# A change to a kernel

A Trainium2 kernel in raw Bass. Each change is traced through the code before it is run; then its result is given, and at the end why.

## The inputs

From the reference program:

~~~python
kernel_name = 'mk_conv_seq_d2_conv_nchw512_r4_e050a8'
~~~

The reference program's inputs, by name, type and shape:

~~~text
x: float32 [2, 128, 32, 32]
L0_conv_bn1_g: float32 [128]
L0_conv_bn1_b: float32 [128]
L0_conv_bn2_g: float32 [128]
L0_conv_bn2_b: float32 [128]
L0_conv_qw: float32 [8, 16, 16]
L0_conv_kw: float32 [8, 16, 16]
L0_conv_vw: float32 [8, 16, 16]
L0_conv_out_w: float32 [128, 128]
L0_conv_out_b: float32 [128]
L0_conv_off_dw_w: float32 [16, 1, 6, 6]
L0_conv_off_dw_b: float32 [16]
L0_conv_off_pw_w: float32 [2, 16]
L0_conv_cpb_w1: float32 [2, 32]
L0_conv_cpb_b1: float32 [32]
L0_conv_cpb_w2: float32 [32, 32]
L0_conv_cpb_b2: float32 [32]
L0_conv_cpb_w3: float32 [32, 1]
L0_conv_cpb_b3: float32 [1]
L0_conv_mlp_w1: float32 [512, 128]
L0_conv_mlp_b1: float32 [512]
L0_conv_mlp_w2: float32 [128, 512]
L0_conv_mlp_b2: float32 [128]
L1_conv_bn1_g: float32 [128]
L1_conv_bn1_b: float32 [128]
L1_conv_bn2_g: float32 [128]
L1_conv_bn2_b: float32 [128]
L1_conv_qw: float32 [8, 16, 16]
L1_conv_kw: float32 [8, 16, 16]
L1_conv_vw: float32 [8, 16, 16]
L1_conv_out_w: float32 [128, 128]
L1_conv_out_b: float32 [128]
L1_conv_off_dw_w: float32 [16, 1, 6, 6]
L1_conv_off_dw_b: float32 [16]
L1_conv_off_pw_w: float32 [2, 16]
L1_conv_cpb_w1: float32 [2, 32]
L1_conv_cpb_b1: float32 [32]
L1_conv_cpb_w2: float32 [32, 32]
L1_conv_cpb_b2: float32 [32]
L1_conv_cpb_w3: float32 [32, 1]
L1_conv_cpb_b3: float32 [1]
L1_conv_mlp_w1: float32 [512, 128]
L1_conv_mlp_b1: float32 [512]
L1_conv_mlp_w2: float32 [128, 512]
L1_conv_mlp_b2: float32 [128]
~~~

## The kernel

This version passes the check below. Parts that the changes do not touch are left out, as marked.

~~~python
from contextlib import ExitStack
import numpy as np
import concourse.bass as bass
from concourse import mybir
F32 = mybir.dt.float32
F32R = mybir.dt.float32r
BF16 = mybir.dt.bfloat16
ALU = mybir.AluOpType
ACT = mybir.ActivationFunctionType
AX_X = mybir.AxisListType.X
LAYERS, B, C, H, W = 2, 2, 128, 32, 32
G, DH = 8, 16
HW = H * W
KS, DF = 6, 4
HD = WD = 8
NKV = HD * WD
HID = 32
FF = 4 * C
OFF_SCALE = 4.0
EPS = 1e-05
PAD = H + 2
SEGS = LAYERS * B
PAIRS = G // 2
UNITS = SEGS * PAIRS
ROWS = CT = 4
STRIDES = 8
PHASES = 2 * UNITS
UNIT_STEPS = 2 * STRIDES
SEG_STEPS = PAIRS * UNIT_STEPS
ALL_STEPS = SEGS * SEG_STEPS
HALF = HW // 2
CHUNKS = HW // 128
MLP_PARTS = FF // 128
UPS = MLP_PARTS // 2
H1_BUFS = 3
H2_BUFS = 2
RING = 3
PRODUCTS = ((0, 0), (0, 1), (0, 2), (1, 0), (1, 1), (2, 0))
FY_ROWS = len(PRODUCTS) * CT
BIAS_ROWS = (FY_ROWS, FY_ROWS + 1, FY_ROWS + 2)
VEC = ["bn1_g", "bn1_b", "bn2_g", "bn2_b", "out_b", "mlp_b2", "dw_b", "w1x", "w1y", "b1", "b3"]
# ... lines 42 to 47 left out
WCOLS = _at
MLP_AT = COLS["mlp_w1"][0]
EARLY = COLS["qw"][1]
CONST, _at = {}, 0
for _name, _n in [("ident", 128), ("gridq", W), ("gridkv", 2), ("neg_x", 1), ("neg_y", CHUNKS), ("ones", 32), ("own", 2),
                  ("part", 3), ("is_bias", 1), ("own_key", 128)]:
    CONST[_name] = (_at, _at + _n)
    _at += _n
CCOLS = _at
BEFORE_SLOTS = {
# ... lines 58 to 68 left out
AFTER_SLOTS = {
# ... lines 70 to 73 left out
SOFTMAX_SLOTS = {("pe", "scores_t"): 2, ("dve", "score_max"): 4, ("pool", "widen_max"): 3,
                 ("pe", "max_off"): 4, ("act", "exp"): 4}
TERMS_SLOT = 12
PROLOGUE = {
# ... lines 78 to 82 left out
LATE_SLOTS = {("dve", "hat_products", 0): 2, ("dve", "hat_products", 1): 2,
              ("pe", "sample", 0): 3, ("dve", "sample_out", 0): 4, ("pe", "keys_values", 0): 5,
              ("act", "keys_values_out", 0): 5}
LAST = 2 * SEGS - 1
PART = HALF // 2
TAIL_SLOTS = {
# ... lines 89 to 94 left out
QK_STRIDE = 6
def plan():
    at = {e: {} for e in ("pe", "act", "dve", "pool")}
    parts = {}
    for (engine, stage, part) in list(BEFORE_SLOTS) + list(AFTER_SLOTS):
        parts[engine, stage] = max(parts.get((engine, stage), 0), part + 1)
    def put(engine, step, stage, n):
        at[engine].setdefault(step, []).append((stage, n))
# ... lines 103 to 121 left out
    for seg in range(1, SEGS):
# ... lines 123 to 125 left out
PLAN = plan()
LAST_STEP = max(max(at) for at in PLAN.values())
RELEASES = {"up_last": MLP_PARTS, "spread": 2, "keys_values": 5, "attend": 2, "mlp_up": 2}
RING_STAGES = ("u_rows", "q", "image_t", "offset", "spread", "sample", "keys_values", "scores_t", "attend",
               "project", "mlp_up", "mlp_down", "up_last")
def ring():
    free = list(range(RING))
    place, filled, emptied = {}, [0] * RING, [0] * RING
    def fill(stage, n):
        pair = free.pop(0)
        before = emptied[pair]
        filled[pair] += 1
        emptied[pair] += RELEASES.get(stage, 1)
        place[stage, n] = (pair, filled[pair], before, emptied[pair])
        return pair
    second = None
    for step in range(-1, LAST_STEP + 1):
        first = fill("z", 2 * step) if 0 <= step < ALL_STEPS else None
        behind, second = second, fill("z", 2 * step + 1) if 0 <= step < ALL_STEPS else None
        free += [pair for pair in (behind, first) if pair is not None]
        for stage, n in PLAN["pe"].get(step, []):
            if (stage, n) == ("attend", LAST):
# ... lines 148 to 153 left out
PLACE = ring()
def build(nc, x_in, consts, weights, x_out, features_dram, fy_dram, reciprocals_dram):
    with ExitStack() as ctx:
        def sb(name, shape, dt=F32):
            return ctx.enter_context(nc.sbuf_tensor(name, shape, dt))
        def ps(name, n):
            return ctx.enter_context(nc.psum_tensor(name, [128, n], F32))
        def sem(name):
            return ctx.enter_context(nc.semaphore(name))
        const = sb("const", [128, CCOLS])
        wts = [sb(f"wts{l}", [128, WCOLS]) for l in range(LAYERS)]
        x = [sb(f"x{b}", [128, HW]) for b in range(B)]
        scale = sb("scale", [128, LAYERS, 2])
        work = sb("work", [128, HW])
        xn = xn2 = attended = work
        qpad = [sb(f"qpad{p}", [128, PAD, PAD]) for p in range(2)]
        image_t = sb("image_t", [128, CHUNKS, C])
        conv_prod = sb("conv_prod", [128, NKV, KS * KS])
        conv = sb("conv", [128, NKV])
        conv_act = sb("conv_act", [128, NKV])
        tanh = sb("tanh", [128, 2, PAIRS])
        coord = sb("coord", [128, 4, 2 * PAIRS])
        pos = sb("pos", [128, 2 * PAIRS, W])
        pos_log = pos_abs = sb("pos_abs", [128, 2 * PAIRS, W])
        feat = pos_sign = sb("pos_sign", [128, 2 * PAIRS, W])
        fy_part = [sb(f"fy_part{s}", [128, PAIRS, W], BF16) for s in range(3)]
        fy_rest = sb("fy_rest", [128, PAIRS, W])
        hat_x = sb("hat_x", [128, 512])
        big = sb("big", [128, MLP_PARTS * HW])
        mlp_h = big[:].rearrange("p (c n) -> p c n", n=HW)
        hat_y = big[:].rearrange("p (k n) -> p k n", k=CHUNKS)
        bilinear = hat_y
        att_sum = sb("att_sum", [128, HW])
        att_den = sb("att_den", [128, HW])
        packed_sums = sb("packed_sums", [128, G * HALF // 128])
        key_y = work[:, 0:512]
        sampled = sb("sampled", [128, 2, NKV])
        keys_t = [sb(f"keys_t{p}", [128, PAIRS, 128]) for p in range(2)]
        values = [sb(f"values{p}", [128, C]) for p in range(2)]
        hxy = [sb(f"hxy{p}", [128, 2, CT, STRIDES, W]) for p in range(2)]
        hx, hy = [hxy[p][:, 0] for p in range(2)], [hxy[p][:, 1] for p in range(2)]
        fy = [sb(f"fy{p}", [128, STRIDES, PAIRS, H], BF16) for p in range(2)]
        h1 = [sb(f"h1_{k}", [128, CT, HALF]) for k in range(H1_BUFS)]
        h2 = [[sb(f"h2_{j}{k}", [128, ROWS // 2, HALF]) for k in range(H2_BUFS)] for j in range(2)]
        w1y_of_key = sb("w1y_of_key", [128, 128])
        u_full = sb("u_full", [128, 128])
        u_rest = sb("u_rest", [128, 128])
        u_part = [sb(f"u_part{s}", [128, 128], BF16) for s in range(3)]
        u_rows = [sb(f"u_rows{l}", [128, 128], BF16) for l in range(LAYERS)]
        neg_max = [sb(f"neg_max{k}", [128, CHUNKS]) for k in range(2)]
        neg_max_wide = sb("neg_max_wide", [128, CHUNKS, NKV], F32R)
        ident_r = sb("ident_r", [128, 128], F32R)
        probs = sb("probs", [128, PAIRS, HW])
        pairs = [ps(f"pair{k}", HW) for k in range(RING)]
        scores = [ps(f"scores{k}", HALF) for k in range(2)]
        const_loaded = sem("const_loaded")
        x_loaded = [sem(f"x_loaded{b}") for b in range(B)]
        early_loaded = [sem(f"early_loaded{l}") for l in range(LAYERS)]
        late_loaded = [sem(f"late_loaded{l}") for l in range(LAYERS)]
        setup_done = sem("setup_done")
        borders_zeroed = sem("borders_zeroed")
        ones_set = sem("ones_set")
        ones_stored = sem("ones_stored")
        xn_ready = sem("xn_ready")
        conv_multiplied = [sem(f"conv_multiplied{k}") for k in range(2)]
        conv_ready = sem("conv_ready")
        gelu_ready = sem("gelu_ready")
        pos_ready = sem("pos_ready")
        logs_ready = sem("logs_ready")
        feat_ready = sem("feat_ready")
        feat_stored = sem("feat_stored")
        fy_ready = sem("fy_ready")
        fy_stored = sem("fy_stored")
        hats_ready = sem("hats_ready")
        hat_x_ready = sem("hat_x_ready")
        bilinear_ready = [sem(f"bilinear_ready{k}") for k in range(2)]
        distances_ready = sem("distances_ready")
        feat_loaded = [sem(f"feat_loaded{p}") for p in range(2)]
        fy_loaded = sem("fy_loaded")
        terms_ready = sem("terms_ready")
        w1y_ready = sem("w1y_ready")
        u_ready = sem("u_ready")
        pair_filled = [sem(f"pair_filled{k}") for k in range(RING)]
        pair_emptied = [sem(f"pair_emptied{k}") for k in range(RING)]
        h1_ready = sem("h1_ready")
        h1_used = sem("h1_used")
        bias_added = sem("bias_added")
        qk_added = sem("qk_added")
        scores_copied = sem("scores_copied")
        max_widened = sem("max_widened")
        max_taken_off = sem("max_taken_off")
        exp_ready = sem("exp_ready")
        sums_packed = sem("sums_packed")
        reciprocal_ready = sem("reciprocal_ready")
        reciprocals_stored = sem("reciprocals_stored")
        reciprocals_spread = sem("reciprocals_spread")
        attended_ready = sem("attended_ready")
        x1_ready = sem("x1_ready")
        xn2_ready = sem("xn2_ready")
        last_sums_ready = sem("last_sums_ready")
        last_inverted = sem("last_inverted")
        last_projected = sem("last_projected")
        last_xn2_ready = sem("last_xn2_ready")
        last_up = sem("last_up")
        last_down = sem("last_down")
        last_out_ready = sem("last_out_ready")
        out_stored = sem("out_stored")
        dve_order = sem("dve_order")
        act_order = sem("act_order")
        def w(l, name):
            a, b = COLS[name]
            return wts[l][:, a:b]
        def cst(name):
            a, b = CONST[name]
            return const[:, a:b]
        def bank(h):
            return slice(HALF * h, HALF * (h + 1))
        def last(part):
            return slice(HALF + PART * part, HALF + PART * (part + 1))
        def part_of(part):
            return slice(PART * part, PART * (part + 1))
        def pair_of(stage, n):
            return pairs[PLACE[stage, n][0]]
        def wait_filled(engine, stage, n):
            pair, filled, _, _ = PLACE[stage, n]
            engine.wait_ge(pair_filled[pair], filled)
        def wait_emptied(engine, stage, n):
            pair, _, _, emptied = PLACE[stage, n]
            engine.wait_ge(pair_emptied[pair], emptied)
        def conv_product(engine, seg, oy):
            q = qpad[seg % 2][:]
            taps = w(seg // B, "dw_w").rearrange("p (a k) -> p a k", a=1).broadcast_to([128, WD, KS * KS])\
                .rearrange("p o (a b) -> p o a b", a=KS)
            window = bass.AP(tensor=q.tensor, offset=q.offset + DF * oy * PAD,
                             ap=[q.ap[0], [DF, WD], [PAD, KS], [1, KS]])
            out = conv_prod[:, WD * oy:WD * (oy + 1)].rearrange("p o (a b) -> p o a b", a=KS)
            return engine.tensor_tensor(out, window, taps, ALU.mult)
        block = ctx.enter_context(nc.Block())
        @block.sync
        def _(sp):
# ... lines 294 to 307 left out
            def store_features(seg):
                sp.wait_ge(feat_ready, seg + 1)
                sp.dma_start(features_dram[seg].rearrange("c u k q -> k (c u) q"), feat[:]).then_inc(feat_stored, 16)
            def store_fy(seg, parts):
                for k, (part, _) in enumerate(PRODUCTS):
                    if part in parts:
                        sp.wait_ge(fy_ready, 3 * seg + part + 1)
                        sp.dma_start(fy_dram[seg, k], fy_part[part][:].rearrange("p u q -> p (u q)")).then_inc(fy_stored, 16)
# ... lines 316 to 329 left out
            def load_fy(seg):
                sp.wait_ge(fy_stored, 16 * len(PRODUCTS) * (seg + 1))
                sp.wait_ge(ones_stored, 16)
                if seg >= 2:
                    wait_filled(sp, "z", 2 * SEG_STEPS * (seg - 1) - 1)
                n = STRIDES * PAIRS * H
                f = fy_dram[seg]
                for r in range(ROWS):
                    src = bass.AP(tensor=f.tensor, offset=f.offset + CT * n * r, ap=[[ROWS * CT * n, 8], [n, CT], [1, n]])
                    sp.dma_start(fy[seg % 2][32 * r:32 * (r + 1)].rearrange("p t u q -> p (t u q)"), src)\
                        .then_inc(fy_loaded, 16)
            def store_out(half):
                b, h = half // 2 % B, half % 2
                wait_emptied(sp, "mlp_down", half)
                sp.dma_start(x_out[b][:, bank(h)], x[b][:, bank(h)]).then_inc(out_stored, 16)
# ... lines 345 to 374 left out
            sp.wait_ge(out_stored, 16 * (2 * B + 1))
        @block.gpsimd
        def _(pool):
            def widen_max(phase):
                wait_emptied(pool, "scores_t", phase)
                if phase:
                    pool.wait_ge(max_taken_off, phase)
                pool.tensor_copy(neg_max_wide[:], neg_max[phase % 2][:].unsqueeze(2).broadcast_to([128, CHUNKS, NKV]))\
                    .then_inc(max_widened, 1)
            stages = {"widen_max": widen_max}
            for p in range(2):
                pool.memset(qpad[p][:], 0.0).then_inc(borders_zeroed, 1)
            pool.memset(fy[0][:], 1.0).then_inc(ones_set, 1)
            for g in range(LAST_STEP + 1):
                for name, n in PLAN["pool"].get(g, []):
                    stages[name](n)
        @block.scalar
        def _(act):
            def relu2(g, j):
                wait_filled(act, "z", 2 * g + j)
                if g >= H2_BUFS:
                    act.wait_ge(bias_added, g - H2_BUFS + 1 + j)
                emptied("z", 2 * g + j, act.activation(h2[j][g % H2_BUFS][:].rearrange("p r n -> p (r n)"),
                                                       pair_of("z", 2 * g + j)[:], ACT.Relu))
            def copy_scores(phase):
                unit, h = phase // 2, phase % 2
                seg = unit // PAIRS
                act.wait_ge(bias_added, STRIDES * (phase + 1) + 1)
                act.wait_ge(qk_added, phase + 1)
                if seg:
                    wait_filled(act, "attend", 2 * (seg - 1) + h)
                act.activation(probs[:, unit % PAIRS, bank(h)], scores[phase % 2][:], ACT.Identity, bias=w(seg // B, "b3"))\
                    .then_inc(scores_copied, 1)
            def ordered(ins):
                ordered.n += 1
                ins.then_inc(act_order, 1)
                act.wait_ge(act_order, ordered.n)
            ordered.n = 0
            def emptied(stage, n, ins):
                ins.then_inc(pair_emptied[PLACE[stage, n][0]], 1)
            def q_out(seg):
                if seg < 2:
                    act.wait_ge(borders_zeroed, 2)
                wait_filled(act, "q", seg)
                inner = qpad[seg % 2][:, 1:H + 1, 1:W + 1]
                emptied("q", seg, act.activation(inner, pair_of("q", seg)[:].rearrange("p (y x) -> p y x", y=H), ACT.Copy))
            def image_t_out(seg):
                wait_filled(act, "image_t", seg)
                emptied("image_t", seg, act.activation(image_t[:].rearrange("p k c -> p (k c)"), pair_of("image_t", seg)[:],
                                                       ACT.Copy))
            def conv_gelu(seg):
                act.wait_ge(conv_ready, 2 * (seg + 1))
                act.activation(conv_act[:], conv[:], ACT.Gelu, bias=w(seg // B, "dw_b")).then_inc(gelu_ready, 1)
            def offset_tanh(seg):
                wait_filled(act, "offset", seg)
                emptied("offset", seg, act.activation(tanh[:].rearrange("p c u -> p (c u)"),
                                                      pair_of("offset", seg)[:, 0:2 * PAIRS], ACT.Tanh))
            def features(seg):
                act.wait_ge(pos_ready, seg + 1)
                ordered(act.activation(pos_abs[:], pos[:], ACT.Abs))
                if seg:
                    act.wait_ge(feat_stored, 16 * seg)
                    act.wait_ge(fy_ready, 3 * seg)
                act.activation(pos_sign[:], pos[:], ACT.Sign).then_inc(logs_ready, 1)
                act.activation(pos_log[:], pos_abs[:], ACT.Ln, bias=1.0).then_inc(logs_ready, 1)
            def spread_out(seg):
                wait_filled(act, "spread", seg)
                here = pair_of("spread", seg)
                emptied("spread", seg, act.activation(hat_x[:], here[:, bank(0)], ACT.Abs, bias=cst("neg_x")))
                emptied("spread", seg, act.activation(key_y, here[:, bank(1)], ACT.Copy))
            def distances(n):
                wait_emptied(act, "spread", n // 4)
                for k in (2 * (n % 4), 2 * (n % 4) + 1):
                    act.activation(hat_y[:, k], key_y, ACT.Abs, bias=cst("neg_y")[:, k:k + 1]).then_inc(distances_ready, 1)
            def attend_out(half):
                wait_filled(act, "attend", half)
                here, h = pair_of("attend", half), half % 2
                emptied("attend", half, act.activation(att_den[:, bank(h)], here[:, bank(0)], ACT.Copy))
                emptied("attend", half, act.activation(att_sum[:, bank(h)], here[:, bank(1)], ACT.Copy))
            def keys_values_out(seg):
                wait_filled(act, "keys_values", seg)
                here = pair_of("keys_values", seg)
                for u in range(PAIRS):
                    rows = slice(32 * u, 32 * (u + 1))
                    emptied("keys_values", seg, act.activation(keys_t[seg % 2][rows, u], here[rows, 0:128], ACT.Copy,
                                                               scale=DH ** -0.5))
                emptied("keys_values", seg, act.activation(values[seg % 2][:], here[:, HALF:HALF + C], ACT.Copy))
            def exp(phase):
                unit, h = phase // 2, phase % 2
                act.wait_ge(max_taken_off, phase + 1)
                act.activation(probs[:, unit % PAIRS, bank(h)], scores[phase % 2][:], ACT.Exp, bias=w(unit // PAIRS // B, "b3"))\
                    .then_inc(exp_ready, 1)
            def mlp_gelu(n):
                half, part = n // UPS, n % UPS
                wait_filled(act, "mlp_up", n)
                for k in range(2):
                    c = 2 * part + k
                    emptied("mlp_up", n, act.activation(mlp_h[:, c, bank(half % 2)], pair_of("mlp_up", n)[:, bank(k)], ACT.Gelu,
                                                        bias=w(half // 2 // B, "mlp_b1")[:, c:c + 1]))
            def gelu_last(part):
                for c in range(MLP_PARTS):
                    act.wait_ge(last_up, MLP_PARTS * part + c // 2 * 2 + 2)
                    emptied("up_last", part, act.activation(mlp_h[:, c, last(part)], pair_of("up_last", part)[:, PART * c:PART * (c + 1)],
                                                            ACT.Gelu, bias=w(LAYERS - 1, "mlp_b1")[:, c:c + 1]))
            stages = {"q_out": q_out, "gelu_last": gelu_last, "image_t_out": image_t_out, "conv_gelu": conv_gelu,
                      "offset_tanh": offset_tanh, "features": features, "spread_out": spread_out,
                      "distances": distances, "attend_out": attend_out,
                      "keys_values_out": keys_values_out, "exp": exp,
                      "mlp_gelu": mlp_gelu}
            act.wait_ge(setup_done, 1)
            ordered(act.activation(conv_act[:, 0:1], keys_t[0][:, 0, 0:1], ACT.Gelu))
            act.wait_ge(const_loaded, 16)
            act.wait_ge(early_loaded[0], 16)
            for name, n in PLAN["act"][-1]:
                stages[name](n)
            for g in range(LAST_STEP + 1):
                if g == SEG_STEPS // 2:
                    act.wait_ge(early_loaded[1], 16)
                if 1 <= g <= ALL_STEPS:
                    relu2(g - 1, 1)
                if g < ALL_STEPS:
                    relu2(g, 0)
                if g > STRIDES and g % STRIDES == 1 and g <= ALL_STEPS + 1:
                    copy_scores(g // STRIDES - 1)
                for name, n in PLAN["act"].get(g, []):
                    stages[name](n)
        @block.vector
        def _(dve):
            def ordered(ins):
                ordered.n += 1
                ins.then_inc(dve_order, 1)
                dve.wait_ge(dve_order, ordered.n)
            ordered.n = 0
            def emptied(stage, n, ins):
                ins.then_inc(pair_emptied[PLACE[stage, n][0]], 1)
            def first_layer(g):
                unit, h, t = g // UNIT_STEPS, g // STRIDES % 2, g % STRIDES
                if g >= H1_BUFS:
                    dve.wait_ge(h1_used, g - H1_BUFS + 1)
                if g % UNIT_STEPS == 0:
                    dve.wait_ge(terms_ready, 2 * (unit + 1))
                ys = slice(H // 2 * h, H // 2 * (h + 1))
                dve.tensor_tensor(h1[g % H1_BUFS][:].rearrange("p c (y x) -> p c y x", x=W),
                                  hx[unit % 2][:, :, t].unsqueeze(2).broadcast_to([128, CT, H // 2, W]),
                                  hy[unit % 2][:, :, t, ys].unsqueeze(3).broadcast_to([128, CT, H // 2, W]), ALU.max)\
                    .then_inc(h1_ready, 1)
            def norm1(seg):
                l, b = seg // B, seg % B
                if seg < B:
                    dve.wait_ge(x_loaded[b], 16)
                else:
                    for h in range(2):
                        wait_emptied(dve, "mlp_down", 2 * (seg - B) + h)
                if seg:
                    dve.wait_ge(distances_ready, CHUNKS * seg)
                dve.tensor_scalar(xn[:], x[b][:], scale[:, l, 0:1], w(l, "bn1_b"), ALU.mult, ALU.add)\
                    .then_inc(xn_ready, 1)
            def conv_products(n):
                seg, part = n // 2, n % 2
                wait_emptied(dve, "q", seg)
                for oy in range(HD // 2 * part, HD // 2 * (part + 1)):
                    conv_product(dve, seg, oy).then_inc(conv_multiplied[part], 1)
            def conv_sum(n):
                seg, part = n // 2, n % 2
                dve.wait_ge(conv_multiplied[part], HD // 2 * (seg + 1))
                if seg >= 1:
                    dve.wait_ge(gelu_ready, seg)
                s = slice(NKV // 2 * part, NKV // 2 * (part + 1))
                dve.tensor_reduce(conv[:, s], conv_prod[:, s], AX_X, ALU.add).then_inc(conv_ready, 1)
            def positions(seg):
                wait_emptied(dve, "offset", seg)
                if seg >= 1:
                    wait_filled(dve, "spread", seg - 1)
                    dve.wait_ge(logs_ready, 2 * seg)
                for xy in range(2):
                    ordered(dve.tensor_scalar(coord[:, 0, PAIRS * xy:PAIRS * (xy + 1)], tanh[:, xy], OFF_SCALE,
                                              cst("gridkv")[:, xy:xy + 1], ALU.mult, ALU.add))
                ordered(dve.tensor_scalar(coord[:, 1], coord[:, 0], 2.0, 1.0 / (HD - 1), ALU.mult, ALU.mult))
                ordered(dve.tensor_scalar(coord[:, 2], coord[:, 1], -1.0, None, ALU.add))
                ordered(dve.tensor_scalar(coord[:, 1], coord[:, 2], 1.0, W / 2.0, ALU.add, ALU.mult))
                ordered(dve.tensor_scalar(coord[:, 3], coord[:, 1], -0.5, None, ALU.add))
                dve.tensor_tensor(pos[:], cst("gridq").unsqueeze(1).broadcast_to([128, 2 * PAIRS, W]),
                                  coord[:, 2].unsqueeze(2).broadcast_to([128, 2 * PAIRS, W]), ALU.subtract)\
                    .then_inc(pos_ready, 1)
            def features_sign(seg):
                dve.wait_ge(logs_ready, 2 * (seg + 1))
                dve.tensor_tensor(feat[:], pos_sign[:], pos_log[:], ALU.mult).then_inc(feat_ready, 1)
                dve.wait_ge(feat_ready, seg + 1)
                if seg:
                    dve.wait_ge(fy_stored, 16 * len(PRODUCTS) * seg)
                y = feat[:, PAIRS:2 * PAIRS]
                dve.tensor_copy(fy_part[0][:], y).then_inc(fy_ready, 1)
                dve.wait_ge(fy_ready, 3 * seg + 1)
                ordered(dve.tensor_tensor(fy_rest[:], y, fy_part[0][:], ALU.subtract))
                dve.tensor_copy(fy_part[1][:], fy_rest[:]).then_inc(fy_ready, 1)
                dve.wait_ge(fy_ready, 3 * seg + 2)
                dve.tensor_tensor(fy_part[2][:], fy_rest[:], fy_part[1][:], ALU.subtract).then_inc(fy_ready, 1)
            def w1y_rows(l):
                dve.wait_ge(late_loaded[l], 16)
                if l:
                    wait_filled(dve, "u_rows", l - 1)
                dve.tensor_scalar(w1y_of_key[:], cst("own_key"), w(l, "w1y"), None, ALU.mult).then_inc(w1y_ready, 1)
            def fy_weights(l):
                wait_filled(dve, "u_rows", l)
                ins = dve.scalar_tensor_tensor(out=u_full[:], in0=w(l, "b2_row"), scalar=cst("is_bias"),
                                               in1=pair_of("u_rows", l)[:, 0:128], op0=ALU.mult, op1=ALU.add)
                emptied("u_rows", l, ins)
                wait_emptied(dve, "u_rows", l)
                ordered(dve.tensor_copy(u_part[0][:], u_full[:]))
                ordered(dve.tensor_tensor(u_rest[:], u_full[:], u_part[0][:], ALU.subtract))
                ordered(dve.tensor_copy(u_part[1][:], u_rest[:]))
                ordered(dve.tensor_tensor(u_part[2][:], u_rest[:], u_part[1][:], ALU.subtract))
                ordered(dve.tensor_scalar(u_full[:], u_part[0][:], cst("part")[:, 0:1], None, ALU.mult))
                ordered(dve.scalar_tensor_tensor(out=u_rest[:], in0=u_part[1][:], scalar=cst("part")[:, 1:2], in1=u_full[:],
                                                 op0=ALU.mult, op1=ALU.add))
                dve.scalar_tensor_tensor(out=u_rows[l][:], in0=u_part[2][:], scalar=cst("part")[:, 2:3], in1=u_rest[:],
                                         op0=ALU.mult, op1=ALU.add).then_inc(u_ready, 1)
                if l == 0:
                    w1y_rows(1)
            def hats(n):
                dve.wait_ge(distances_ready, CHUNKS // 2 * (n + 1))
                if n % 2 == 0:
                    dve.tensor_scalar(hat_x[:], hat_x[:], 1.0, 1.0, ALU.min, ALU.subtract).then_inc(hat_x_ready, 1)
                    dve.wait_ge(hat_x_ready, n // 2 + 1)
                y = hat_y[:, 4 * (n % 2):4 * (n % 2) + 4]
                dve.tensor_scalar(y, y, 1.0, 1.0, ALU.min, ALU.subtract).then_inc(hats_ready, 1)
            def hat_products(n):
                seg, part = n // 2, n % 2
                dve.wait_ge(hats_ready, 2 * seg + 1 + part)
                for k in range(CHUNKS // 2 * part, CHUNKS // 2 * (part + 1)):
                    dve.tensor_tensor(bilinear[:, k], hat_y[:, k], hat_x[:], ALU.mult).then_inc(bilinear_ready[part], 1)
            def sample_out(seg):
                wait_filled(dve, "sample", seg)
                if seg >= 1:
                    wait_filled(dve, "keys_values", seg - 1)
                emptied("sample", seg, dve.tensor_tensor(
                    sampled[:], pair_of("sample", seg)[:, 0:128].rearrange("p (h k) -> p h k", h=2),
                    cst("own").unsqueeze(2).broadcast_to([128, 2, NKV]), ALU.mult))
            def hidden_terms(unit):
                l, p = unit // PAIRS // B, unit % 2
                dve.wait_ge(feat_loaded[p], 16 * ROWS * (unit // 2 + 1))
                dve.tensor_scalar(hx[p], hx[p], w(l, "w1x"), w(l, "b1"), ALU.mult, ALU.add).then_inc(terms_ready, 1)
                dve.tensor_scalar(hy[p], hy[p], w(l, "w1y"), -1.0, ALU.mult, ALU.mult).then_inc(terms_ready, 1)
            def score_max(phase):
                wait_filled(dve, "scores_t", phase)
                if phase >= 2:
                    dve.wait_ge(max_widened, phase - 1)
                emptied("scores_t", phase, dve.tensor_reduce(
                    neg_max[phase % 2][:], pair_of("scores_t", phase)[:, 0:HALF].rearrange("p (n j) -> p n j", j=NKV), AX_X,
                    ALU.max, negate=True))
            def reciprocal(half):
                dve.wait_ge(sums_packed, 16 * (half + 1))
                dve.reciprocal(packed_sums[:], packed_sums[:]).then_inc(reciprocal_ready, 1)
            def divide(half):
                here = bank(half % 2)
                dve.wait_ge(reciprocals_spread, 16 * (half + 1))
                wait_emptied(dve, "attend", half)
                if half // 2 + 1 < SEGS:
                    dve.wait_ge(distances_ready, CHUNKS * (half // 2 + 2))
                dve.tensor_tensor(attended[:, here], att_sum[:, here], att_den[:, here], ALU.mult).then_inc(attended_ready, 1)
            def residual1(half):
                l, b, here = half // 2 // B, half // 2 % B, bank(half % 2)
                wait_filled(dve, "project", half)
                emptied("project", half, dve.scalar_tensor_tensor(
                    out=x[b][:, here], in0=pair_of("project", half)[:, 0:HALF], scalar=w(l, "out_b"), in1=x[b][:, here],
                    op0=ALU.add, op1=ALU.add))
                wait_emptied(dve, "project", half)
                dve.tensor_scalar(xn2[:, here], x[b][:, here], scale[:, l, 1:2], w(l, "bn2_b"), ALU.mult, ALU.add)\
                    .then_inc(xn2_ready, 1)
            def residual2(half):
                l, b, here = half // 2 // B, half // 2 % B, bank(half % 2)
                wait_filled(dve, "mlp_down", half)
                emptied("mlp_down", half, dve.scalar_tensor_tensor(
                    out=x[b][:, here], in0=pair_of("mlp_down", half)[:, 0:HALF], scalar=w(l, "mlp_b2"), in1=x[b][:, here],
                    op0=ALU.add, op1=ALU.add))
            def invert_last(part):
                here = pair_of("attend", LAST)
                dve.wait_ge(last_sums_ready, 1)
                dve.reciprocal(att_den[:, last(part)], here[:, part_of(part)]).then_inc(last_inverted, 1)
                dve.wait_ge(last_inverted, part + 1)
                wait_filled(dve, "attend", LAST)
                emptied("attend", LAST, dve.tensor_tensor(attended[:, last(part)], here[:, last(part)], att_den[:, last(part)],
                                                          ALU.mult))
            def residual1_last(part):
                dve.wait_ge(last_projected, part + 1)
                here = x[B - 1][:, last(part)]
                ordered(dve.scalar_tensor_tensor(out=here, in0=scores[part][:, 0:PART], scalar=w(LAYERS - 1, "out_b"),
                                                 in1=here, op0=ALU.add, op1=ALU.add))
                dve.tensor_scalar(xn2[:, last(part)], here, scale[:, LAYERS - 1, 1:2], w(LAYERS - 1, "bn2_b"), ALU.mult, ALU.add)\
                    .then_inc(last_xn2_ready, 1)
            def residual2_last(part):
                dve.wait_ge(last_down, part + 1)
                here = x[B - 1][:, last(part)]
                dve.scalar_tensor_tensor(out=here, in0=scores[part][:, 0:PART], scalar=w(LAYERS - 1, "mlp_b2"),
                                         in1=here, op0=ALU.add, op1=ALU.add).then_inc(last_out_ready, 1)
            def set_up(l):
                dve.wait_ge(early_loaded[l], 16)
                for k, name in ((0, "bn1_g"), (1, "bn2_g")):
                    ordered(dve.tensor_scalar(scale[:, l, k:k + 1], w(l, name), float(1.0 / np.sqrt(1.0 + EPS)), None,
                                              ALU.mult))
            stages = {"norm1": norm1, "conv_sum": conv_sum, "positions": positions, "fy_weights": fy_weights,
                      "features_sign": features_sign, "hats": hats, "w1y_rows": w1y_rows, "conv_products": conv_products,
# ... lines 677 to 679 left out
                      "residual1_last": residual1_last, "residual2_last": residual2_last}
            ordered(dve.memset(keys_t[0][:], 0.0))
            dve.memset(keys_t[1][:], 0.0).then_inc(setup_done, 1)
            dve.wait_ge(const_loaded, 16)
            ordered(dve.tensor_copy(ident_r[:], cst("ident")))
            set_up(0)
            for name, n in PLAN["dve"][-1]:
# ... lines 687 to 694 left out
        def _(pe):
            def key_rows(r):
                return slice(32 * r, 32 * (r + 1))
            def z_of(g, r):
                return pair_of("z", 2 * g + r // 2)[:, bank(r % 2)]
            def correction(g, r, **flags):
                unit, h, t = g // UNIT_STEPS, g // STRIDES % 2, g % STRIDES
                y = fy[unit // PAIRS % 2][key_rows(r), t, unit % PAIRS, H // 2 * h:H // 2 * (h + 1)]
                return pe.matmul(z_of(g, r), u_rows[unit // PAIRS // B][key_rows(r)],
                                 y.unsqueeze(2).broadcast_to([32, H // 2, W]), **flags)
            def corrections(g):
                if g:
                    correction(g - 1, 2, start=False, stop=True)
                    filled("z", 2 * (g - 1) + 1, correction(g - 1, 3, start=False, stop=True))
                if g < ALL_STEPS:
                    unit = g // UNIT_STEPS
                    if g % UNIT_STEPS == 0:
                        pe.wait_ge(fy_loaded, 16 * ROWS * (unit // PAIRS + 1))
                        pe.wait_ge(u_ready, unit // PAIRS // B + 1)
                    turn("z", 2 * g)
                    correction(g, 0, start=True, stop=False)
                    correction(g, 1, start=True, stop=False)
            def layer2(g):
                l = g // UNIT_STEPS // PAIRS // B
                turn("z", 2 * g + 1)
                pe.wait_ge(h1_ready, g + 1)
                for r in range(ROWS):
                    for c in range(CT):
                        ins = pe.matmul(z_of(g, r)[32 * c:32 * (c + 1)], w(l, "w2")[key_rows(r), key_rows(r)],
                                        h1[g % H1_BUFS][key_rows(r), c], start=r >= 2, stop=r < 2)
                    if r == 1:
                        filled("z", 2 * g, ins)
                ins.then_inc(h1_used, 1)
            def layer3(g):
                for step, rows in ((g - 1, (0, 1)), (g - 2, (2, 3))):
                    if not 0 <= step < ALL_STEPS:
                        continue
                    phase, t = step // STRIDES, step % STRIDES
                    l = step // (SEG_STEPS * B)
                    if t == 0 and phase >= 2:
                        pe.wait_ge(exp_ready, phase - 1)
                    wait_emptied(pe, "z", 2 * step + rows[0] // 2)
                    for r in rows:
                        ins = pe.matmul(scores[phase % 2][32 * r:32 * (r + 1)], w(l, "w3")[:, 32 * t:32 * (t + 1)],
                                        h2[rows[0] // 2][step % H2_BUFS][:, r % 2], start=t == 0, stop=t == STRIDES - 1,
                                        skip_group_check=True)
                ins.then_inc(bias_added, 1)
            def queries_keys(phase):
                unit, h = phase // 2, phase % 2
                seg, u = unit // PAIRS, unit % PAIRS
                wait_emptied(pe, "keys_values", seg)
                for c in range(CT):
                    k = slice(32 * c, 32 * (c + 1))
                    ins = pe.matmul(scores[phase % 2][k], keys_t[seg % 2][:, u, k],
                                    qpad[seg % 2][:, 1 + H // 2 * h:1 + H // 2 * (h + 1), 1:W + 1],
                                    start=False, stop=False, skip_group_check=True)
                ins.then_inc(qk_added, 1)
            def turn(stage, n):
                pair, _, before, _ = PLACE[stage, n]
                if before:
                    pe.wait_ge(pair_emptied[pair], before)
            def filled(stage, n, ins):
                ins.then_inc(pair_filled[PLACE[stage, n][0]], 1)
            def u_of_layer(l):
                pe.wait_ge(late_loaded[l], 16)
                pe.wait_ge(w1y_ready, l + 1)
                turn("u_rows", l)
                filled("u_rows", l, pe.matmul(pair_of("u_rows", l)[:, 0:128], w1y_of_key[:], w(l, "w2"), start=True, stop=True))
            def q(seg):
                pe.wait_ge(xn_ready, seg + 1)
                turn("q", seg)
                for h in range(2):
                    ins = pe.matmul(pair_of("q", seg)[:, bank(h)], w(seg // B, "qw"), xn[:, bank(h)], start=True, stop=True)
                filled("q", seg, ins)
            def image_transpose(seg):
                turn("image_t", seg)
                for k in range(CHUNKS):
                    s = slice(128 * k, 128 * (k + 1))
                    ins = pe.transpose(pair_of("image_t", seg)[:, s], xn[:, s], cst("ident"))
                filled("image_t", seg, ins)
            def offset(seg):
                pe.wait_ge(gelu_ready, seg + 1)
                turn("offset", seg)
                pw = w(seg // B, "pw").rearrange("p (h n) -> p h n", h=2)
                for h in range(2):
                    ins = pe.matmul(pair_of("offset", seg)[NKV * h:NKV * (h + 1), 0:2 * PAIRS], conv_act[:], pw[:, h],
                                    start=True, stop=True)
                filled("offset", seg, ins)
            def spread(seg):
                pe.wait_ge(pos_ready, seg + 1)
                turn("spread", seg)
                for n in range(2 * PAIRS):
                    ins = pe.matmul(pair_of("spread", seg)[:, 128 * n:128 * (n + 1)],
                                    coord[:, 3, n:n + 1].broadcast_to([128, 128]), cst("ident"), start=True, stop=True)
                filled("spread", seg, ins)
            def sample(seg):
                wait_emptied(pe, "image_t", seg)
                for k in range(2):
                    pe.wait_ge(bilinear_ready[k], 4 * (seg + 1))
                turn("sample", seg)
                for k in range(CHUNKS):
                    for u in range(PAIRS):
                        ins = pe.matmul(pair_of("sample", seg)[32 * u:32 * (u + 1), 0:128],
                                        image_t[:, k, 32 * u:32 * (u + 1)],
                                        bilinear[:, k, 128 * u:128 * (u + 1)], start=k == 0, stop=k == CHUNKS - 1)
                filled("sample", seg, ins)
            def keys_values(seg):
                wait_emptied(pe, "sample", seg)
                turn("keys_values", seg)
                s = sampled[:].rearrange("p h k -> p (h k)")
                here = pair_of("keys_values", seg)
                pe.matmul(here[:, 0:128], w(seg // B, "kw"), s, start=True, stop=True)
                filled("keys_values", seg, pe.matmul(here[:, HALF:HALF + C], s, w(seg // B, "vw"), start=True, stop=True))
            def scores_transpose(phase):
                unit, h = phase // 2, phase % 2
                pe.wait_ge(scores_copied, phase + 1)
                turn("scores_t", phase)
                for k in range(CHUNKS // 2):
                    s = slice(128 * k, 128 * (k + 1))
                    ins = pe.transpose(pair_of("scores_t", phase)[:, s], probs[:, unit % PAIRS, bank(h)][:, s], cst("ident"))
                filled("scores_t", phase, ins)
            def max_off(phase):
                pe.wait_ge(max_widened, phase + 1)
                for k in range(CHUNKS // 2):
                    ins = pe.matmul(scores[phase % 2][:, 128 * k:128 * (k + 1)],
                                    neg_max_wide[:, 2 * k:2 * (k + 1)].rearrange("p n j -> p (n j)"),
                                    ident_r[:], start=False, stop=True, skip_group_check=True)
                ins.then_inc(max_taken_off, 1)
            def attend(half):
                seg, h = half // 2, half % 2
                pe.wait_ge(exp_ready, 2 * PAIRS * (seg + 1) - 1 + h)
                turn("attend", half)
                for k, of in enumerate((lambda u: cst("ones"), lambda u: values[seg % 2][:, 32 * u:32 * (u + 1)])):
                    for u in range(PAIRS):
                        ins = pe.matmul(pair_of("attend", half)[32 * u:32 * (u + 1), bank(k)], of(u),
                                        probs[:, u, bank(h)], start=True, stop=True)
                    if half == LAST and k == 0:
                        ins.then_inc(last_sums_ready, 1)
                filled("attend", half, ins)
            def project(half):
                pe.wait_ge(attended_ready, half + 1)
                turn("project", half)
                filled("project", half, pe.matmul(pair_of("project", half)[:, 0:HALF], w(half // 2 // B, "out_w"),
                                                  attended[:, bank(half % 2)], start=True, stop=True))
            def mlp_up(n):
                half, part = n // UPS, n % UPS
                pe.wait_ge(xn2_ready, half + 1)
                turn("mlp_up", n)
                for k in range(2):
                    c = 2 * part + k
                    ins = pe.matmul(pair_of("mlp_up", n)[:, bank(k)], w(half // 2 // B, "mlp_w1")[:, 128 * c:128 * (c + 1)],
                                    xn2[:, bank(half % 2)], start=True, stop=True)
                filled("mlp_up", n, ins)
            def mlp_down(half):
                turn("mlp_down", half)
                for part in range(UPS):
                    wait_emptied(pe, "mlp_up", UPS * half + part)
                for c in range(MLP_PARTS):
                    ins = pe.matmul(pair_of("mlp_down", half)[:, 0:HALF], w(half // 2 // B, "mlp_w2")[:, 128 * c:128 * (c + 1)],
                                    mlp_h[:, c, bank(half % 2)], start=c == 0, stop=c == MLP_PARTS - 1)
                filled("mlp_down", half, ins)
            def project_last(part):
                pair, _, _, emptied = PLACE["attend", LAST]
                pe.wait_ge(pair_emptied[pair], emptied - 1 + part)
                pe.wait_ge(exp_ready, PHASES - 1 + part)
                pe.matmul(scores[part][:, 0:PART], w(LAYERS - 1, "out_w"), attended[:, last(part)], start=True, stop=True,
                          skip_group_check=True).then_inc(last_projected, 1)
            def up_last(part):
                pe.wait_ge(last_xn2_ready, part + 1)
                turn("up_last", part)
                for c in range(MLP_PARTS):
                    pe.matmul(pair_of("up_last", part)[:, PART * c:PART * (c + 1)], w(LAYERS - 1, "mlp_w1")[:, 128 * c:128 * (c + 1)],
                              xn2[:, last(part)], start=True, stop=True, skip_group_check=True).then_inc(last_up, 1)
            def down_last(part):
                pair, _, _, emptied = PLACE["up_last", part]
                for c in range(MLP_PARTS):
                    pe.wait_ge(pair_emptied[pair], emptied - MLP_PARTS + 1 + c)
                    ins = pe.matmul(scores[part][:, 0:PART], w(LAYERS - 1, "mlp_w2")[:, 128 * c:128 * (c + 1)],
                                    mlp_h[:, c, last(part)], start=c == 0, stop=c == MLP_PARTS - 1, skip_group_check=True)
                ins.then_inc(last_down, 1)
# ... lines 875 to 896 left out
def lay_out_weights(get):
    out = np.zeros((128, WCOLS), np.float32)
    def put(name, a):
        lo, hi = COLS[name]
        out[:, lo:hi] = np.reshape(a, (128, hi - lo))
    for name in ("bn1_g", "bn1_b", "bn2_g", "bn2_b", "out_b", "mlp_b2"):
        put(name, get(name))
    put("dw_b", np.tile(get("off_dw_b"), G))
    put("w1x", np.tile(get("cpb_w1")[0], ROWS))
    put("w1y", np.tile(get("cpb_w1")[1], ROWS))
    put("b1", np.tile(get("cpb_b1"), ROWS))
    put("b2_row", np.broadcast_to(np.tile(get("cpb_b2"), CT), (128, 128)))
    put("b3", np.tile(get("cpb_b3"), 128))
    put("mlp_b1", get("mlp_b1").reshape(MLP_PARTS, 128).T)
    put("dw_w", np.tile(get("off_dw_w").reshape(DH, KS * KS), (G, 1)))
# ... lines 912 to 933 left out
def constants():
    out = np.zeros((128, CCOLS), np.float32)
    p = np.arange(128)
    def put(name, a):
        lo, hi = CONST[name]
        out[:, lo:hi] = a
# ... lines 940 to 942 left out
    put("gridkv", np.stack([p % NKV % WD, p % NKV // WD], 1))
    put("neg_x", -(p % W)[:, None])
    put("neg_y", -4 * np.arange(CHUNKS)[None, :] - (p // W)[:, None])
    put("ones", p[:, None] // NKV == np.arange(32)[None, :] // DH)
    put("own", (p // DH % 2)[:, None] == np.arange(2)[None, :])
    row = p % 32
    of = np.full(32, -1)
    for k, (_, t) in enumerate(PRODUCTS):
        of[CT * k:CT * (k + 1)] = t
    for t, k in enumerate(BIAS_ROWS):
        of[k] = t
    put("part", of[row][:, None] == np.arange(3)[None, :])
    put("is_bias", ((row >= BIAS_ROWS[0]) & (row <= BIAS_ROWS[-1]))[:, None])
    put("own_key", (row < FY_ROWS)[None, :] & (row % CT == (p // HID)[:, None]))
    return out
def kernel(**inputs):
# ... lines 959 to 966 left out
    args = [nc.dram_tensor(n, a.shape, F32, kind="ExternalInput").ap() for n, a in arrays.items()]
    out = nc.dram_tensor("out_dram", (B, C, HW), F32, kind="ExternalOutput").ap()
    features = nc.dram_tensor("features_dram", (SEGS, 2, PAIRS, 2 * NKV, W), F32, kind="Internal").ap()
    fy_rows = nc.dram_tensor("fy_dram", (SEGS, 8, 128, PAIRS * H), BF16, kind="Internal").ap()
    reciprocals = nc.dram_tensor("reciprocals_dram", (2 * SEGS, G, HALF), F32, kind="Internal").ap()
# ... lines 972 to 975 left out
~~~

## The check

Each version is built for the chip and then run in the instruction-level simulator with its race detector on. The run must end, and the outputs must be finite and agree with the reference within bounds. A version can fail by a data race, a semaphore race, a deadlock, NaN or inf, wrong values, a read of memory that it has not written, or a refusal by the build. The simulator fills memory that was never written with NaN and refuses most reads of bytes that still belong to an earlier tile. The race detector takes semaphore waits and drains, with what follows from them, as order. Queue order serves between TensorE's matmuls and transposes, except in the row-tile case below; on another engine it does not order a compute instruction's write after an earlier compute instruction's read, whatever the distance. It also counts as data races, when nothing orders them, two engines on one PSUM bank and 32-partition quadrant, reads included; two matmuls from different row tiles of one tiling mode into one bank and quadrant; and two Pool instructions in which different Q7 cores both read or both write the same 16 partitions, the cores being counted from each operand's start partition. A wait on an engine's compute instruction covers its earlier compute instructions. Most reads of SBUF or PSUM bytes last written under another tensor's name are refused, padding included.

## Change 1, to the kernel above

~~~diff
--- before.py
+++ after.py
@@ -219,6 +219,8 @@
         conv_ready = sem("conv_ready")
         gelu_ready = sem("gelu_ready")
         pos_ready = sem("pos_ready")
+        coord_ready = sem("coord_ready")
+        first_abs_ready = sem("first_abs_ready")
         logs_ready = sem("logs_ready")
         feat_ready = sem("feat_ready")
         feat_stored = sem("feat_stored")
@@ -430,12 +432,15 @@
                 emptied("offset", seg, act.activation(tanh[:].rearrange("p c u -> p (c u)"),
                                                       pair_of("offset", seg)[:, 0:2 * PAIRS], ACT.Tanh))
             def features(seg):
-                act.wait_ge(pos_ready, seg + 1)
-                ordered(act.activation(pos_abs[:], pos[:], ACT.Abs))
                 if seg:
+                    act.wait_ge(pos_ready, seg + 1)
+                    ordered(act.activation(pos_abs[:], pos[:], ACT.Abs))
                     act.wait_ge(feat_stored, 16 * seg)
                     act.wait_ge(fy_ready, 3 * seg)
-                act.activation(pos_sign[:], pos[:], ACT.Sign).then_inc(logs_ready, 1)
+                    act.activation(pos_sign[:], pos[:], ACT.Sign).then_inc(logs_ready, 1)
+                else:
+                    ordered(act.activation(conv_act[:, 0:1], cst("ones")[:, 0:1], ACT.Ln, bias=1.0))
+                    act.wait_ge(first_abs_ready, 1)
                 act.activation(pos_log[:], pos_abs[:], ACT.Ln, bias=1.0).then_inc(logs_ready, 1)
             def spread_out(seg):
                 wait_filled(act, "spread", seg)
@@ -551,14 +556,23 @@
                                               cst("gridkv")[:, xy:xy + 1], ALU.mult, ALU.add))
                 ordered(dve.tensor_scalar(coord[:, 1], coord[:, 0], 2.0, 1.0 / (HD - 1), ALU.mult, ALU.mult))
                 ordered(dve.tensor_scalar(coord[:, 2], coord[:, 1], -1.0, None, ALU.add))
-                ordered(dve.tensor_scalar(coord[:, 1], coord[:, 2], 1.0, W / 2.0, ALU.add, ALU.mult))
-                ordered(dve.tensor_scalar(coord[:, 3], coord[:, 1], -0.5, None, ALU.add))
                 dve.tensor_tensor(pos[:], cst("gridq").unsqueeze(1).broadcast_to([128, 2 * PAIRS, W]),
                                   coord[:, 2].unsqueeze(2).broadcast_to([128, 2 * PAIRS, W]), ALU.subtract)\
                     .then_inc(pos_ready, 1)
+                if seg == 0:
+                    dve.wait_ge(pos_ready, 1)
+                    dve.scalar_tensor_tensor(out=pos_abs[:], in0=pos[:], scalar=-1.0, in1=pos[:], op0=ALU.mult, op1=ALU.max)\
+                        .then_inc(first_abs_ready, 1)
+                    dve.tensor_scalar(pos_sign[:], pos[:], 0.0, 2.0, ALU.is_ge, ALU.mult).then_inc(logs_ready, 1)
+                ordered(dve.tensor_scalar(coord[:, 1], coord[:, 2], 1.0, W / 2.0, ALU.add, ALU.mult))
+                dve.tensor_scalar(coord[:, 3], coord[:, 1], -0.5, None, ALU.add).then_inc(coord_ready, 1)
             def features_sign(seg):
                 dve.wait_ge(logs_ready, 2 * (seg + 1))
-                dve.tensor_tensor(feat[:], pos_sign[:], pos_log[:], ALU.mult).then_inc(feat_ready, 1)
+                if seg:
+                    dve.tensor_tensor(feat[:], pos_sign[:], pos_log[:], ALU.mult).then_inc(feat_ready, 1)
+                else:
+                    dve.scalar_tensor_tensor(out=feat[:], in0=pos_sign[:], scalar=-1.0, in1=pos_log[:], op0=ALU.add, op1=ALU.mult)\
+                        .then_inc(feat_ready, 1)
                 dve.wait_ge(feat_ready, seg + 1)
                 if seg:
                     dve.wait_ge(fy_stored, 16 * len(PRODUCTS) * seg)
@@ -781,7 +795,7 @@
                                     start=True, stop=True)
                 filled("offset", seg, ins)
             def spread(seg):
-                pe.wait_ge(pos_ready, seg + 1)
+                pe.wait_ge(coord_ready, seg + 1)
                 turn("spread", seg)
                 for n in range(2 * PAIRS):
                     ins = pe.matmul(pair_of("spread", seg)[:, 128 * n:128 * (n + 1)],
~~~

### Trace

1. Hunks in order.
   - Two semaphores are added, `coord_ready` and `first_abs_ready`.
   - ACT `features`: for seg 1 to 3 the old body stays. For seg 0 it drops the `pos_ready` wait, Abs and Sign, writes `conv_act[:, 0:1]` with an Ln, waits `first_abs_ready` and runs the Ln on `pos_abs`.
   - DVE `positions`: the `pos` write moves ahead of the second `coord[:, 1]` write and the `coord[:, 3]` write. At seg 0 DVE writes `pos_abs` and `pos_sign`. The `coord[:, 3]` write now increments `coord_ready` instead of being `ordered`.
   - DVE `features_sign`: at seg 0 it computes `(pos_sign - 1) * pos_log`.
   - PE `spread` waits `coord_ready` instead of `pos_ready`.

2. Values at seg 0. `pos_abs` is max(-1*pos, pos), which is |pos| exactly. `pos_sign` is `(pos is_ge 0.0) * 2.0`, so 2 or 0. In `features_sign`, `op0=ALU.add` with -1.0 gives +1 or -1, then `op1=ALU.mult` with the log. Does the zero case differ from Sign, which gives 0? There the log is ln(0+1), about 0, so the product is about 0 either way. The values agree. Segs 1 to 3 hold a real sign from ACT and use the plain product, and the branches use the same condition on both engines.

3. Are the coordinates unchanged by the move? `pos` needs only `coord[:, 2]`, whose write is `ordered` before it. The moved write `coord[:, 1]` = (coord2 + 1) * 16 reads `coord[:, 2]`, which nothing rewrites in that segment. `coord[:, 1]` was last read by the `ordered` write of `coord[:, 2]`, so the overwrite follows a completed read. `coord[:, 3]` reads `coord[:, 1]` after an `ordered` wait. All of these are sound.

4. The last instruction is no longer `ordered`: who closes its hazards across segments? At seg 1, `positions` writes `coord[:, 1]`, which the seg 0 `coord[:, 3]` instruction read. Before that DVE passes `wait_filled(dve, "spread", 0)`. The spread matmuls followed `pe.wait_ge(coord_ready, 1)`, incremented by that very instruction. The chain DVE read, `coord_ready`, PE, `pair_filled`, DVE wait therefore orders it. The same chain protects `coord[:, 3]` against PE's read and `coord[:, 2]` against both of its readers. For the last segment, seg 3, nothing rewrites them.

5. PE side: `coord_ready` is incremented once per segment, reaching 1, 2, 3, 4, and `spread(seg)` waits seg + 1. PE reads only `coord[:, 3]` and `ident`. The increment comes later on DVE than `pos_ready`, so everything the old wait covered remains covered. No DVE wait between `pos` and `coord[:, 3]` depends on PE or ACT: only `pos_ready` ≥ 1 and `dve_order`, both self-fed. No cycle appears.

6. `pos` hazards at seg 0. DVE writes `pos`, increments `pos_ready`, waits for 1, then the abs reads it. The sign instruction reads it too. This wait is needed, since the Trainium skill's page on VectorE perf modes says the DRAIN does not make a same-engine read-after-write safe; it is present. The seg 1 `pos` write follows `dve.wait_ge(logs_ready, 2)`, which requires the DVE sign increment; the sign's completion covers the earlier abs as well. Both reads are closed.

7. `pos_abs`/`pos_log` share one buffer. DVE writes it and increments `first_abs_ready`; ACT waits 1 and rewrites it in place with Ln. DVE reads the result after `logs_ready` ≥ 2. At seg 1 ACT rewrites `pos_abs` after `pos_ready` ≥ 2, incremented by a DVE instruction later than `features_sign(0)`. Could `positions(1)` sit ahead of `features_sign(0)` in the omitted plan? Those lines are left out; this hazard exists identically in segs 1 to 3 and in the old seg 0, and the diff does not change the queue order of the stages.

8. `feat`/`pos_sign` share one buffer. At seg 0 there is no earlier store or reader, so the sign write needs no wait. `features_sign(0)` reads DVE-written `pos_sign`: is that read ordered? `logs_ready` ≥ 2 can only be met by both seg 0 increments, one from DVE and one from ACT. At seg 1 ACT's Sign follows `feat_stored` ≥ 16 and `fy_ready` ≥ 3, which cover the DMA and the DVE users of `feat`.

9. `logs_ready` now has two incrementing engines with no order between them at seg 0. Can different increments meet one wait? The printed waits at this stage are `features_sign(0)` and `positions(1)`, both for 2. Increment 3 comes from ACT at seg 1, after `pos_ready` ≥ 2, which is after the `positions(1)` wait for 2. It also needs `fy_ready` ≥ 3, which lies after the wait in `features_sign(0)`. So exactly the two seg 0 increments serve either wait, and no printed wait asks for 1. Later values 3 to 8 are all ACT's, two per segment. The count remains 2 * (seg + 1).

10. The warm-up Ln writes `conv_act[:, 0:1]`, a live buffer. Does it harm `offset(0)`, which uses `conv_act` as the stationary operand? The offset matmuls increment `pair_filled`, and `offset_tanh(0)` on ACT waits for it. Whether `offset_tanh(0)` precedes `features(0)` is in omitted rows, but the old `features(0)` waited `pos_ready`, which needs `wait_emptied(dve, "offset", 0)`, which only `offset_tanh(0)` feeds. The opposite order would have deadlocked, so ACT has passed that wait. Earlier writers, the seg 0 Gelu included, are also behind that chain. `conv_gelu(1)` later overwrites the whole buffer, and the warm-up's `ordered` wait separates the two writes. Its input is `cst("ones")`, loaded before via `const_loaded`; ln(1) or ln(2) is finite.

11. Did the removed `pos_ready` wait at seg 0 protect anything else on ACT, such as the `tanh` rewrite in `offset_tanh(1)`? `first_abs_ready` is incremented after `pos_ready` has been awaited on DVE, later than every read of `tanh`. For `tanh` it gives the same order.

12. Operand legality. All new DVE operands are fp32 SBUF tensors of [128, 8, 32] starting at partition 0, so both inputs of each two-input instruction start in one quadrant. Immediates are fp32. The in-place outputs have the same access pattern as an input. No PSUM and no new buffer is touched; two more semaphores stay under the 256 on the core, of which some are reserved, for the names printed.

13. Weighing. No fault follows from the printed lines. The riskiest access is the warm-up write into `conv_act`, closed by `wait_filled(act, "offset", seg)` in `offset_tanh`; next is the mixed `logs_ready`, closed because every early wait asks for the full 2. The forecast is that the version passes, the remaining doubt being the omitted plan rows.

Verdict before the run: it passes the check (chance of passing: 90 in 100).

### Result

The version passed the check. It also gave the right result on a Trainium2 chip.

## Why change 1 passed

A near version produced NaN or inf:

~~~text
NonfiniteError: dt.float32@const_set+171:[[337, 128], [1, 1]]_acted has 64 nonfinite elements, 50%
~~~

From that version to this one:

~~~diff
--- before.py
+++ after.py
@@ -440,5 +440,5 @@
                     act.activation(pos_sign[:], pos[:], ACT.Sign).then_inc(logs_ready, 1)
                 else:
-                    ordered(act.activation(conv_act[:, 0:1], cst("ones")[:, 0:1], ACT.Ln))
+                    ordered(act.activation(conv_act[:, 0:1], cst("ones")[:, 0:1], ACT.Ln, bias=1.0))
                     act.wait_ge(first_abs_ready, 1)
                 act.activation(pos_log[:], pos_abs[:], ACT.Ln, bias=1.0).then_inc(logs_ready, 1)
~~~

The easiest place to break is the throwaway Ln at seg 0. Its result is never used, but the checker tests it for finiteness. Its input is column 0 of `ones`, which `constants` fills with `p[:, None] // NKV == np.arange(32)[None, :] // DH`. With `NKV` 64 and `DH` 16, that column is 1 on partitions 0 to 63 and 0 on 64 to 127. ACTIVATE computes func(scale * in + bias), as the ScalarE skill page states.

The near version omitted `bias=1.0`, so half the partitions took Ln of 0. Its message reports exactly that: 64 nonfinite elements, 50%, in a [128, 1] activation on `const`. With `bias=1.0` the results are ln 2 and ln 1, both finite.

The scratch column in `conv_act` is free by then. The offset matmuls have read it, because `offset_tanh(0)` waits `wait_filled(act, "offset", seg)` and must stand ahead of `features(0)` on ACT: DVE could not signal `first_abs_ready` otherwise, and ACT would deadlock. The real Ln waits `first_abs_ready`, raised by the DVE abs. `features_sign(0)` waits `logs_ready` for 2, which needs both the DVE sign and the ACT Ln. The moved coordinates reach `spread` through `coord_ready`, raised by the `coord[:, 3]` write itself.

The trace in hindsight. The forecast was right. Step 10 decided it: it found the warm-up's results to be "ln(1) or ln(2)", and the recount gives ln 2 on 64 partitions and ln 1 on the other 64. It did not name `bias=1.0` as what keeps the zeros finite, and step 13 ranked the overwrite of `conv_act` first and the mixed `logs_ready` next, and did not list the value of the warm-up as a risk.

Step 7 rested on the left-out plan rows for the order of `positions(1)` and `features_sign(0)`, and step 10 on them for `conv_gelu(1)` coming after `features(0)`. The pass settles both doubts for this schedule.

To carry over. When a change adds a dummy activation whose result is discarded, evaluate the function on every partition of the actual input, because a constant named `ones` can hold zeros and this checker rejects a nonfinite intermediate. Then check that the scratch target's last reader has finished.
